# A change to a kernel

A Trainium2 kernel in raw Bass. Each change is traced through the code before it is run; then its result is given, and at the end why.

## The inputs

From the reference program:

~~~python
kernel_name = 'mk_cond_seq_d2_seqx_r4_d69f15'
~~~

The reference program's inputs, by name, type and shape:

~~~text
x: float32 [16, 256, 256]
cond_1024: float32 [16, 256]
condB_cfgscale: float32 [16]
L0_cond_norm_in_w: float32 [256]
L0_cond_pre_w: float32 [256, 256]
L0_cond_harm_w: float32 [256, 16]
L0_cond_harm_b: float32 [256]
L0_cond_style_w: float32 [256, 256]
L0_cond_merge_w: float32 [256, 512]
L0_cond_merge_b: float32 [256]
L0_cond_ffn_w1: float32 [1024, 256]
L0_cond_ffn_b1: float32 [1024]
L0_cond_ffn_w2: float32 [256, 1024]
L0_cond_ffn_b2: float32 [256]
L0_cond_norm_out_w: float32 [256]
L1_cond_W_ada: float32 [256, 256]
L1_cond_b_ada: float32 [256]
L1_cond_ln1_g: float32 [256]
L1_cond_ln1_b: float32 [256]
L1_cond_Wqkv: float32 [3072, 256]
L1_cond_qn_g: float32 [64]
L1_cond_qn_b: float32 [64]
L1_cond_kn_g: float32 [64]
L1_cond_kn_b: float32 [64]
L1_cond_Wout: float32 [256, 1024]
L1_cond_mlp_g: float32 [256]
L1_cond_mlp_b: float32 [256]
L1_cond_Wgate: float32 [8, 256]
L1_cond_fc1s: float32 [8, 1024, 256]
L1_cond_b1s: float32 [8, 1024]
L1_cond_fc2s: float32 [8, 256, 1024]
L1_cond_b2s: float32 [8, 256]
~~~

## The kernel

This version passes the check below. Parts that the changes do not touch are left out, as marked.

~~~python
from contextlib import ExitStack
import numpy as np
import concourse.bass as bass
from concourse import mybir
F32 = mybir.dt.float32
F32R = mybir.dt.float32r
I32 = mybir.dt.int32
U32 = mybir.dt.uint32
ALU = mybir.AluOpType
ACT = mybir.ActivationFunctionType
AX = mybir.AxisListType.X
P = 128
NB, T, D = 16, 256, 256
TT, KT = T // P, D // P
TOKENS = NB * T
# ... lines 16 to 26 left out
def live(b):
    return not isinstance(b, int) or 0 <= b < NB
# ... lines 29 to 46 left out
        self.before = self.base + self.n
# ... lines 48 to 97 left out
def build(nc, a, out):
    top = ExitStack()
    with top:
# ... lines 101 to 108 left out
        x1_rows = nc.dram_tensor("x1_rows", [TOKENS, D], F32).ap()
# ... lines 110 to 126 left out
        norm_sems = sems(mid, "x1_in spread_in spread_out normed_x tr_h out_h a_hi a_lo x1_out")
# ... lines 128 to 133 left out
        first_block(nc, a, exponent, banks, ident, x1_rows, hbias, cols, target_rows, load_attention,
                    (landing, qk_raw, v_raw, center, att_loaded, hi_done, lo_pool), rows_of, sbuf, sems)
        attention(nc, exponent, (landing, o_raw, wgate, hi_done, lo_pool, stored), rows_of, banks, ident, x1_rows, hbias, cols, x2_rows, logit,
# ... lines 137 to 143 left out
def first_block(nc, a, exponent, banks, ident, x1_rows, hbias, cols, target_rows, load_attention, weights, rows_of, sbuf, sems):
    landing, qk_raw, v_raw, center, att_loaded, hi_done, lo_pool = weights
    wq_h, wq_l, x_t, fold, fold_h, fold_l, stats, moment, var_eps, rstd, norm_sems = rows_of
    x1_in, spread_in, spread_out, normed_x, tr_h, out_h, a_hi, a_lo, x1_out = norm_sems
    s = ExitStack()
    with s:
# ... lines 150 to 155 left out
        space, taken = landing[:, :, :].rearrange("p i n -> p (i n)"), 0
        def part(rows, n):
            nonlocal taken
            taken += n
            return space[0:rows, taken - n:taken]
        raw = part(P, 5632)
        cond_t, silu_t, style_w, ada_w = (part(P, KT * n).rearrange("p (k n) -> p k n", k=KT) for n in (NB, NB, D, D))
        harm, harm_w, harm_b = part(16, T), part(16, D), part(P, D)
        trow, tsq, tss, cfg = part(NB, D + 2), part(NB, D), part(NB, 1), part(NB, 1)
        (consts_in, tables_in, biases_in, lo_dve, silu_done, setup_done, hbias_done,
         gate_sum, gate_done, target_sq, target_ready, target_root, row_done, row_out, pre_w_in, merge_w_in, w1_in, w2_in) = sems(
            s, "consts_in tables_in biases_in lo_dve silu_done setup_done hbias_done "
               "gate_sum gate_done target_sq target_ready target_root row_done row_out pre_w_in merge_w_in w1_in w2_in")
        pieces = [(pre_h, pre_l, 0, KT * D, a["pre_w"], KT, pre_w_in), (mrg_h, mrg_l, 512, 2 * KT * D, a["merge_w"], 2 * KT, merge_w_in),
                  (w1_h, w1_l, 1536, KT * F1, a["ffn_w1"], KT, w1_in), (w2_h, w2_l, 3584, F1 // P * D, a["ffn_w2"], F1 // P, w2_in)]
        def load_piece(eng, i):
            _, _, at, n, src, k, arrived = pieces[i]
            eng.dma_start(raw[:, at:at + n].rearrange("p (k n) -> p k n", k=k), src.rearrange("(k p) n -> p k n", p=P)).then_inc(arrived, 16)
        def high_part(eng, i):
            hi, _, at, n, _, _, arrived = pieces[i]
            eng.wait_ge(arrived, 16)
            nc.scalar.activation(hi[:, :, :].rearrange("p k n -> p (k n)"), raw[:, at:at + n], ACT.Copy).then_inc(hi_done, 1)
        def low_part(eng, ops, i):
            hi, lo, at, n, _, _, _ = pieces[i]
            eng.wait_ge(hi_done, i + 1)
            return ops.tensor_tensor(lo[:, :, :].rearrange("p k n -> p (k n)"), raw[:, at:at + n],
                                     hi[:, :, :].rearrange("p k n -> p (k n)").bitcast(F32), ALU.subtract)
        x_again, x_b2, x1 = (sbuf(s, n, [P, TT, D]) for n in ("x_again", "x_b2", "x1"))
        xT = sbuf(s, "xT", [P, KT, T])
        xT_h, xT_l = (sbuf(s, f"xT_{p}", [P, KT, T], F32R) for p in "hl")
        trow_b = sbuf(s, "trow_b", [P, D + 2])
        junk_act, junk = sbuf(s, "junk_act", [P, 2, TT, D]), sbuf(s, "junk", [P, D])
        x_sums, x_root, g_sums, g_root, y_sums, y_root = (sbuf(s, n, [P, TT]) for n in "x_sums x_root g_sums g_root y_sums y_root".split())
        dots, mix, keep = (sbuf(s, n, [P, TT]) for n in ("dots", "mix", "keep"))
        xn = sbuf(s, "xn", [P, TT, D])
        ones = sbuf(s, "ones_row", [1, P])
        xnT = sbuf(s, "xnT", [P, KT, T + 3])
        pair = sbuf(s, "pair", [P, KT, T + 2])
        gf = sbuf(s, "gf", [P, TT, D])
        gfs = sbuf(s, "gfs", [P, TT, D])
        blend = sbuf(s, "blend", [P, TT, D])
        bl_h, bl_l = (sbuf(s, f"bl_{p}", [P, KT, T], F32R) for p in "hl")
        y = sbuf(s, "y", [P, TT, D])
        hn = sbuf(s, "hn", [P, TT, D])
        hT = sbuf(s, "hT", [P, KT, T])
        h_h, h_l = (sbuf(s, f"h_{p}", [P, KT, T], F32R) for p in "hl")
        hid = sbuf(s, "hid", [P, F1 // P, T])
        hid_h, hid_l = (sbuf(s, f"hid_{p}", [P, F1 // P, T], F32R) for p in "hl")
        xn_bank, pre_bank, mrg_bank, out_bank, hn_bank, bl_bank = banks[0], banks[1], banks[2], banks[3], banks[6], banks[7]
        ffn_bank = banks[4:6]
        (exponent_set, x_in, xT_in, row_in, x_squared, x_scaled, x_kept, xn_T, xnT_out, padded, paired, folded, fold_split,
         pre_done, gf_done, gf_squared, dotted, blended, bl_T, bl_hi, bl_lo, xT_hi, xT_lo, mrg_done, y_done, y_squared,
         hn_done, h_T, hT_out, h_split, ffn1_done, gelu_done, hid_hi, hid_lo, ffn2_done, x1_done, x_again_in,
         x_ready, x_rooted, g_ready, g_rooted, y_ready, y_rooted, centered, wq_hi, wv_hi, wq_lo, q_scaled, links) = sems(s, "exponent_set x_in xT_in row_in x_squared x_scaled x_kept xn_T xnT_out padded paired folded fold_split "
                       "pre_done gf_done gf_squared dotted blended bl_T bl_hi bl_lo xT_hi xT_lo mrg_done y_done y_squared "
                       "hn_done h_T hT_out h_split ffn1_done gelu_done hid_hi hid_lo ffn2_done x1_done x_again_in "
                       "x_ready x_rooted g_ready g_rooted y_ready y_rooted centered wq_hi wv_hi wq_lo q_scaled first_links")
        FIRST, LAST = -4, NB
        wq_banks = [banks[i] for i in (0, 1, 2, 6, 0, 1, 2, 6)]
        row_bank = banks[7]
        def at(t, step):
            return isinstance(t, int) and t == step
        def first(b):
            return isinstance(b, int) and b == 0
        def steps(step):
            for t in range(FIRST, LAST + 1):
                step(t)
        with nc.Block() as block:
            @block.sync
            def _(sp):
                def load_x(b):
                    sp.dma_start(x_t[:, :, :], a["x"][bass.ds(b * T, T), :].rearrange("(t p) d -> p t d", p=P)).then_inc(x_in, 16)
                def load_row(b):
                    sp.dma_start(trow_b[:, :], target_rows[bass.ds(b, 1), :].to_broadcast([P, D + 2])).then_inc(row_in, 16)
                load_x(0)
                sp.dma_start(ident[:, :], a["ident"]).then_inc(tables_in, 16)
                sp.dma_start(cols[:, :], a["cols"]).then_inc(tables_in, 16)
                for t, src in ((cond_t, a["cond"].rearrange("(k p) b -> p k b", p=P)),
                               (style_w, a["style_w"].rearrange("(k p) n -> p k n", p=P)), (cfg, a["cfg"]),
                               (harm, a["harm"]), (harm_w, a["harm_w"]), (harm_b, a["harm_b"].unsqueeze(0).to_broadcast([P, D])),
# ... lines 236 to 241 stand in the diff
                        sp.wait_ge(setup_done, 3)
                        sp.wait_ge(gate_sum, 1)
                        sp.wait_ge(hbias_done, 1)
                        load_attention(sp)
                    b = t + 3
                    if live(b) and not at(t, -3):
                        wait(sp, blended, 1, b - 1, 1)
                        load_row(b)
                    b = t
                    if live(b):
                        wait(sp, x_kept, 1, b - 1, 1)
                        sp.dma_start(x_again[:, :, :], a["x"][bass.ds(b * T, T), :].rearrange("(t p) d -> p t d", p=P)).then_inc(x_again_in, 16)
                    b = t + 3
                    if live(b):
                        wait(sp, xT_lo, 1, b - 1, 1)
                        sp.dma_start(xT[:, :, :], a["xT"][bass.ds(b * D, D), :].rearrange("(k p) t -> p k t", p=P)).then_inc(xT_in, 16)
                    if at(t, -3):
                        for tile, src in ((merge_b, a["merge_b"]), (ffn_b2, a["ffn_b2"])):
                            sp.dma_start(tile[:, :], src.unsqueeze(0).to_broadcast([P, D])).then_inc(biases_in, 16)
                        sp.wait_ge(row_done, 1)
                        sp.dma_start(target_rows, trow).then_inc(row_out, 16)
                        sp.wait_ge(row_out, 16)
                    b = t + 5
                    if live(b):
                        wait(sp, x_scaled, 1, b - 1, 1)
                        load_x(b)
                    b = t - 1
                    if live(b):
                        wait(sp, x1_done, 1, b, 1)
                        sp.dma_start(x1_rows[bass.ds(b * T, T), :].rearrange("(t p) d -> p t d", p=P), x1[:, :, :]).then_inc(x1_out, 16)
                    if at(t, NB - 3):
                        sp.wait_ge(x_scaled, NB)
                        sp.wait_ge(x1_out, 16)
                        sp.dma_start(x_t[:, :, :], x1_rows[0:T, :].rearrange("(t p) d -> p t d", p=P)).then_inc(x1_in, 16)
                steps(step)
            @block.tensor
            def _(pe):
                def transposes(bank, src):
                    for k in range(KT):
                        for t in range(TT):
                            last = nc.tensor.transpose(bank[:, k * T + t * P:k * T + (t + 1) * P], src[:, t, k * P:(k + 1) * P], ident[:, :])
                    return last
                def setup_products():
                    pe.wait_ge(consts_in, 16 * 7)
                    for k in range(KT):
                        last = nc.tensor.matmul(banks[3][0:NB, 0:D], cond_t[:, k, :], style_w[:, k, :],
                                                start=(k == 0), stop=(k == KT - 1))
                    last.then_inc(setup_done, 1)
                    for t in range(TT):
                        last = nc.tensor.matmul(banks[4][:, t * D:(t + 1) * D], harm[:, t * P:(t + 1) * P], harm_w, start=True, stop=True)
                    last.then_inc(setup_done, 1)
                def ada_products():
                    pe.wait_ge(silu_done, 1)
                    for m in range(KT):
                        for k in range(KT):
                            last = nc.tensor.matmul(banks[5][:, m * NB:(m + 1) * NB], ada_w[:, k, m * P:(m + 1) * P],
                                                    silu_t[:, k, :], start=(k == 0), stop=(k == KT - 1))
                    last.then_inc(setup_done, 1)
                def pre(b):
                    if first(b):
                        pe.wait_ge(lo_dve, 1)
                    wait(pe, fold_split, 1, b, 1)
                    wait(pe, gf_done, 1, b - 1, 1)
                    for t in range(TT):
                        last = product(nc, pre_bank[:, t * D:(t + 1) * D],
                                       lambda k: (fold_h[:, k, t * P:(t + 1) * P], fold_l[:, k, t * P:(t + 1) * P]),
                                       lambda k: (pre_h[:, k, :], pre_l[:, k, :]), range(KT))
                    last.then_inc(pre_done, 1)
                    if first(b):
                        pe.wait_ge(exponent_set, 2)
                        pe.wait_ge(row_done, 1)
                        nc.tensor.matmul(bl_bank[:, 0:D + 2], ones[:, :], trow[0:1, :], start=True, stop=True).then_inc(setup_done, 1)
                def ffn1(b, g):
                    if first(b):
                        pe.wait_ge(lo_dve, 2)
                        pe.wait_ge(gate_sum, 1)
                        pe.wait_ge(hbias_done, 1)
                    wait(pe, h_split, 1, b, 1)
                    wait(pe, gelu_done, G1, b, g - 1)
                    for m in (2 * g, 2 * g + 1):
# ... lines 322 to 366 left out
                def step(t):
# ... lines 368 to 390 left out
                    if at(t, NB - 1):
                        pe.wait_ge(normed_x, TT)
                        pe.wait_ge(bl_lo, NB)
                        transposes(row_bank, x_t).then_inc(tr_h, 1)
# ... lines 395 to 422 left out
            def _(act):
# ... lines 424 to 440 left out
                def step(t):
# ... lines 442 to 484 left out
                    if live(next_):
                        wait(act, x_in, 16, next_, 16)
                        wait(act, x_rooted, 1, next_ - 1, 1)
                        squares(x_t, junk_act[:, 0, :, :], x_sums).then_inc(x_squared, 1)
# ... lines 489 to 503 left out
                    if at(t, NB - 1):
                        act.wait_ge(tr_h, 1)
# ... lines 506 to 581 left out
            def _(dve):
# ... lines 583 to 594 left out
                def step(t):
# ... lines 596 to 630 left out
                    if at(t, NB - 1):
                        dve.wait_ge(spread_out, 1)
                        for n in range(TT):
                            nc.vector.tensor_scalar(x_t[:, n, :], x_t[:, n, :], moment[:, n, 0:1], rstd[:, n:n + 1], ALU.subtract, ALU.mult).then_inc(normed_x, 1)
# ... lines 635 to 694 left out
                    if live(old):
                        wait(dve, ffn2_done, TT, old, TT)
                        wait(dve, x_kept, 1, old, 1)
                        wait(dve, x1_out, 16, old - 1, 16)
# ... lines 699 to 702 left out
                    if live(next_):
                        wait(dve, x_rooted, 1, next_, 1)
                        wait(dve, xn_T, 1, next_ - 1, 1)
                        for i in range(TT):
                            last = nc.vector.tensor_scalar(xn[:, i, :], x_t[:, i, :], x_root[:, i:i + 1], None, ALU.mult)
                        last.then_inc(x_scaled, 1)
                    if at(t, NB - 2):
                        dve.wait_ge(x1_in, 16)
                        for n in range(TT):
                            last = nc.vector.bn_stats(stats[:, n, :], x_t[:, n, :])
# ... lines 713 to 762 left out
    before = (t, s - 1) if s > 0 else (t - 1, PAIRS - 1)
# ... lines 764 to 778 left out
def attention(nc, exponent, weights, rows_of, banks, ident, x1_rows, hbias, cols, x2_rows, logit, out, a, halves, sbuf, sems):
    landing, o_raw, wgate, wo_hi, wo_lo, (x2_stored, x2n_stored, ew_stored) = weights
    FIRST_HI, FIRST_LO = 4, 1
    wq_h, wq_l, x1, aT, a_h, a_l, stats, moment, var_eps, rstd, norm_sems = rows_of
    x1_in, spread_in, spread_out, normed_x, tr_h, out_h, a_hi, a_lo, x1_out = norm_sems
    s = ExitStack()
    with s:
# ... lines 786 to 796 left out
        qT_h, qT_l, kT_h, kT_l = (sbuf(s, n, [P, 12, T], F32R) for n in ("qT_h", "qT_l", "kT_h", "kT_l"))
# ... lines 798 to 806 left out
        tr, chunk_bank, score_bank, pT_bank, o_bank = banks[0], banks[1:3], banks[3:5], banks[5:7], banks[7]
        (x1_again_in, tr_proj, tr_x2, tr_gates, tr_qk, out_proj, out_x2, out_gates, out_qk,
         qk_hi, qk_lo, chunk_done, chunk_out, summed, rooted, seeded, normed, scored, lowest, exped, inverted, shared, pT_done, pT_act, pT_dve,
         pv_done, o_hi, o_lo, x2_done, ew_piece, out_spread, out_root, out_normed, links) = sems(
            s, "x1_again_in tr_proj tr_x2 tr_gates tr_qk out_proj out_x2 out_gates out_qk "
               "qk_hi qk_lo chunk_done chunk_out summed rooted seeded normed scored lowest exped inverted shared pT_done pT_act pT_dve "
               "pv_done o_hi o_lo x2_done ew_piece out_spread out_root out_normed att_links")
        def first(b):
            return isinstance(b, int) and b == 0
        last_proj = chunk_bank[0], tr
        def proj_bank(b, n):
            return chunk_bank[n] if b < NB - 2 else tr
        def fill_bank(b):
            return score_bank[0] if b >= NB - 2 else tr
        def closing(b):
            return isinstance(b, int) and b == NB - 1
        def o_at(q, its):
            return q + 2 * its if q < 2 else q + 2
        def alone(b, q):
            return (b, q) >= (NB - 2, PAIRS - 2)
        def values_bank(b, q):
            if alone(b, q):
                return (o_bank if q % 2 else chunk_bank[1])[:, 0:T]
            return o_bank[:, q % 2 * T:(q % 2 + 1) * T]
        def result_of(b, q, n):
            return values_bank(b, q) if n == 1 else o_bank[:, :]
        def o_part(o, q, its, n):
            return o[:, o_at(q, its):o_at(q, its) + n, :].rearrange("p k t -> p (k t)")
        def wait_x2(eng, b):
            if closing(b):
                wait(eng, out_proj, TT, b, TT)
            else:
                wait(eng, x2_done, 1, b, 1)
        def block_of(parts, j, its):
            e = QK_ORDER[j]
            part = parts[e % QKC // 2]
            at = 4 + 4 * its if e % 2 else 0
            return part[:, at:at + 4, e // QKC * P:(e // QKC + 1) * P]
        def raw_block(j):
            return raw[:, QK_ORDER[j], :].rearrange("p (m n) -> p m n", m=4)
        drained = {"h": out_h, "x2": out_x2, "gates": out_gates, "qk": out_qk}
        def tr_free(eng, t, name, j):
            at = [f[:2] for f in TR_FILLS].index((name, j))
            while True:
                at -= 1
                if at < 0:
                    at, t = at + len(TR_FILLS), t - 1
                    if isinstance(t, int) and t < -3:
                        return
                n, j, _ = TR_FILLS[at]
                b = t + TR_LAG[n]
                if live(b):
                    eng.wait_ge(drained[n], b * TR_PER[n] + j + 1)
                    return
        def steps(step):
            for t in range(-2, NB + 2):
                step(t, t % 2)
        with nc.Block() as block:
            @block.sync
            def _(sp):
                def piece(tensor, b, odd):
                    return tensor[bass.ds((b - odd) * (P // 8), P // 4), :].rearrange("r (c n) -> (r c) n", n=512)
                def load_piece(b, odd):
                    sp.dma_start(ew_raw[:, :], piece(a[("fc1s", "fc2s")[odd]], b, odd)).then_inc(ew_piece, 16)
                def store_piece(b, odd):
                    wait(sp, ew_piece, 32, b, 32)
                    for n, part in enumerate((ew_h, ew_l)):
                        sp.dma_start(piece(halves[odd * 2 + n], b, odd), part[:, :].bitcast(F32)).then_inc(ew_stored, 16)
                def step(t, odd):
                    if t == -1:
                        sp.wait_ge(x1_out, 16 * NB)
                        load_piece(0, 0)
                    b = t - 2
                    if live(b):
                        wait(sp, out_normed, TT, b, TT)
                        sp.dma_start(x2_rows[bass.ds(b * T, T), :].rearrange("(t p) d -> p t d", p=P), x2n[:, :, :]).then_inc(x2n_stored, 16)
                    b = t - 1
                    if live(b):
                        wait(sp, tr_x2, 1, b - 1, 1)
                        wait(sp, x2_stored, 16, b - 1, 16)
# ... lines 887 to 893 stand in the diff
                        store_piece(t, odd)
                    if live(t) and live(t + 1):
                        load_piece(t + 1, 1 - odd)
                    b = t - 1
                    if live(b):
                        wait_x2(sp, b)
                        sp.dma_start(out[bass.ds(b * T, T), :].rearrange("(t p) d -> p t d", p=P), x2[:, :, :]).then_inc(x2_stored, 16)
                steps(step)
            @block.tensor
            def _(pe):
                def scores(t, s, odd):
                    if s == 0:
                        wait(pe, qk_lo, 8, t, 6)
                    if s == 4:
                        wait(pe, qk_lo, 8, t, 8)
                    wait(pe, exped, H, t, 2 * s)
                    at = s if s < 4 else s + 4 * odd
                    for n in range(TT):
                        for i, (q, k) in enumerate(((qT_h, kT_h), (qT_h, kT_l), (qT_l, kT_h))):
                            for side in range(2):
                                r = slice(side * HD, (side + 1) * HD)
                                mm = nc.tensor.matmul(score_bank[side][:, n * T:(n + 1) * T], q[r, at, n * P:(n + 1) * P],
                                                      k[r, at, :], start=(i == 0), stop=(i == 2))
                                if n == TT - 1 and i == 2:
                                    mm.then_inc(scored, 1)
                def transposes(b, q):
                    wait(pe, pT_act, PAIRS, b, q)
                    wait(pe, pT_dve, PAIRS, b, q)
                    for side in range(2):
                        wait(pe, shared, H, b, 2 * q + side + 1)
                        for m in range(TT):
                            for n in range(TT):
                                last = nc.tensor.transpose(pT_bank[side][:, m * T + n * P:m * T + (n + 1) * P],
                                                           prob[q % 2 * 2 + side][:, n, m * P:(m + 1) * P], ident[:, :])
                        last.then_inc(pT_done, 1)
                def values(b, q, its):
                    wait(pe, pT_act, PAIRS, b, q + 1)
                    wait(pe, pT_dve, PAIRS, b, q + 1)
                    wait(pe, o_lo, PAIRS, b, q - 1 if alone(b, q) else q - q % 2)
                    if (b, q) == (NB - 2, PAIRS - 2):
                        wait(pe, chunk_out, 12, NB - 1, 12)
                    if q == 0:
                        wait(pe, chunk_out, 12, b, 12)
                    for m in range(TT):
                        for side in range(2):
                            h = 2 * q + side
                            last = nc.tensor.matmul(values_bank(b, q)[side * HD:(side + 1) * HD, :], v[its][:, m, h * HD:(h + 1) * HD],
                                                    pT[q % 2 * 2 + side][:, m, :], start=(m == 0), stop=(m == TT - 1))
                    last.then_inc(pv_done, 1)
                def project(b, n, its):
                    wait(pe, o_lo, PAIRS, b, PAIRS)
                    if b < NB - 2:
                        wait(pe, chunk_out, 12, b + 2, 7 + n)
                    else:
                        wait(pe, out_gates, 1, b - 1, 1)
                        wait(pe, out_proj, TT, b, n)
                    if first(b):
                        pe.wait_ge(wo_lo, FIRST_LO + 4)
                    product(nc, proj_bank(b, n)[:, 0:D], lambda k: (o_h[:, o_at(k, its), n * P:(n + 1) * P], o_l[:, o_at(k, its), n * P:(n + 1) * P]),
                            lambda k: (wo_h[:, k, :], wo_l[:, k, :]), range(HW // P)).then_inc(tr_proj, 1)
                def project_last(k, its):
                    wait(pe, o_lo, PAIRS, NB - 1, k + 1)
                    if k == 0:
                        wait(pe, chunk_out, 12, NB - 1, 12)
                        wait(pe, out_proj, TT, NB - 2, TT)
                    for n in range(TT):
                        oh, ol = (o[:, o_at(k, its), n * P:(n + 1) * P] for o in (o_h, o_l))
                        for i, (l, r) in enumerate(((oh, wo_h), (oh, wo_l), (ol, wo_h))):
                            last = nc.tensor.matmul(last_proj[n][:, 0:D], l, r[:, k, :], start=(k == 0 and i == 0),
                                                    stop=(k == PAIRS - 1 and i == 2))
                        if k == PAIRS - 1:
                            last.then_inc(tr_proj, 1)
                def chunk(b, j):
                    n, c = CHUNKS[j]
                    if j == 0:
                        wait(pe, a_hi, 1, b, 1)
                        wait(pe, a_lo, 1, b, 1)
                    wait(pe, chunk_out, 12, b, j - 1)
                    if j in (8, 9):
                        wait(pe, out_proj, TT, b - 2, j - 7)
# ... lines 974 to 977 left out
                def fill(t, i):
# ... lines 979 to 994 left out
                    if name == "h":
# ... lines 996 to 998 left out
                        last.then_inc(tr_h, 1)
# ... lines 1000 to 1028 left out
                        b, q, _ = pair_at(t, s, 1, odd)
                        if live(t):
                            scores(t, s, odd)
                        if live(b):
                            transposes(b, q)
                        fill(t, 2 * s)
                        for c, j in chunks_at(t, s):
                            if live(c):
                                chunk(c, j)
                        if not closing(t):
                            if s in PROJ_PAIRS and live(t - 1):
                                project(t - 1, PROJ_PAIRS.index(s), 1 - odd)
                            fill(t, 2 * s + 1)
                        for b, q, its in values_at(t, s, odd):
                            if live(b):
                                values(b, q, its)
                        if closing(t) and s in PROJ_PAIRS:
                            project(t - 1, PROJ_PAIRS.index(s), 1 - odd)
                        if closing(t) and s >= 4:
                            for k in range(0 if s == 4 else s - 3, s - 2):
                                project_last(k, odd)
                        if closing(t):
                            fill(t, 2 * s + 1)
                steps(step)
            @block.scalar
            def _(act):
                def exps(t, s, sides):
                    for side in sides:
                        at = s % 2 * 2 + side
                        wait(act, lowest, H, t, 2 * s + side + 1)
                        wait(act, pT_done, H, t, 2 * s + side - 3)
                        for n in range(TT):
                            last = nc.scalar.activation(prob[at][:, n, :], score_bank[side][:, n * T:(n + 1) * T], ACT.Exp,
                                                        bias=shift[:, at, n:n + 1], scale=-1.0, accum_out=denom[:, at, n:n + 1])
                        last.then_inc(exped, 1)
                def seeds(b, n):
                    wait(act, rooted, 2 * TT, b, 2 * n + 1)
                    nc.scalar.activation(logs[:, :], ssq[:, n, :], ACT.Ln).then_inc(seeded, 1)
                    wait(act, seeded, 2 * TT, b, 2 * n + 1)
                    wait(act, normed, 8, b - 1, (n + 1) * QKC)
                    nc.scalar.activation(rq[:, n, :], logs[:, :], ACT.Exp, scale=-0.5).then_inc(seeded, 1)
                def empty(b, name, j, its):
                    if name is None or not live(b) or name == "h" and first(b):
                        return
                    if name == "h":
                        wait(act, tr_h, 1, b, 1)
                        wait(act, a_lo, 1, b - 1, 1)
                        for k in range(KT):
                            last = nc.scalar.activation(aT[:, k, :], tr[:, k * T:(k + 1) * T], ACT.Identity,
                                                        bias=hbias[:, k, bass.ds(b, 1)], scale=cols[:, LN1_G + k:LN1_G + k + 1])
                        last.then_inc(out_h, 1)
                    if name == "qk":
                        wait(act, tr_qk, 8, b, j + 1)
                        g = QN_G if QK_ORDER[j] % QKC < 2 else KN_G
                        nc.scalar.activation(raw_block(j), tr[:, :].rearrange("p (m n) -> p m n", m=4), ACT.Identity,
                                             bias=cols[:, g + 1:g + 2], scale=cols[:, g:g + 1]).then_inc(out_qk, 1)
                    if name == "x2":
                        wait(act, tr_x2, 1, b, 1)
                        nc.scalar.activation(x2T[:, :, :].rearrange("p k n -> p (k n)"), fill_bank(b)[:, :], ACT.Copy).then_inc(out_x2, 1)
                    if name == "gates":
                        wait(act, tr_gates, 1, b, 1)
                        nc.scalar.activation(logit[:, bass.ds(b * TT, TT), :], fill_bank(b)[:, 0:TT * E].rearrange("p (n e) -> p n e", n=TT), ACT.Copy).then_inc(out_gates, 1)
                def projected(b, n):
                    wait(act, tr_proj, TT, b, n + 1)
                    wait(act, tr_gates, 1, b - 1, 1)
                    nc.scalar.activation(proj[:, n, :], proj_bank(b, n)[:, 0:D], ACT.Copy).then_inc(out_proj, 1)
                def chunk(b, j, odd):
                    n, c = CHUNKS[j]
                    wait(act, chunk_done, 12, b, j + 1)
                    if c < QKC:
                        e = n * QKC + c
                        wait(act, qk_lo, 8, b - 1, QK_ORDER.index(e) + 1)
                        nc.scalar.activation(raw[:, e, :], chunk_bank[j % 2][:, :], ACT.Copy)
                        wait(act, summed, 8, b, e - 1)
                        nc.scalar.activation(raw_sq[e % 2][:, :], chunk_bank[j % 2][:, :], ACT.Square).then_inc(chunk_out, 1)
                    else:
                        wait(act, pv_done, PAIRS, b - 2, PAIRS)
                        if isinstance(b, int) and b == 1:
                            act.wait_ge(wo_lo, FIRST_LO + 4)
                        nc.scalar.activation(v[1 - odd][:, n, (c - QKC) * 512:(c - QKC + 1) * 512], chunk_bank[j % 2][:, :], ACT.Copy).then_inc(chunk_out, 1)
# ... lines 1109 to 1114 stand in the diff
                    for s in range(PAIRS):
                        if not closing(t) and not closing(t - 1):
                            if s - 1 in PROJ_PAIRS and live(t - 1):
                                projected(t - 1, PROJ_PAIRS.index(s - 1))
                            empty(*fill_at(t, 2 * s - 1), 1 - odd)
                        for b, q, its, n in taken_at(t, s, odd):
                            if live(b):
                                wait(act, pv_done, PAIRS, b, q + n)
                                if q in (0, 2):
                                    wait(act, tr_proj, TT, b - (2 if q == 0 else 1), TT)
                                nc.scalar.activation(o_part(o_h, q, its, n), result_of(b, q, n), ACT.Copy).then_inc(o_hi, n)
                        if closing(t) or closing(t - 1):
                            empty(*fill_at(t, 2 * s - 1), 1 - odd)
                        for n in range(TT):
                            if live(t + 1) and s == SEED_PAIR[n]:
                                seeds(t + 1, n)
                        late = t == LAST_NEAR[0] and s == PAIRS - 1
                        if live(t):
                            exps(t, s, (0,))
                        if not late:
                            empty(*fill_at(t, 2 * s), 1 - odd)
                        if live(t):
                            exps(t, s, (1,))
                        b, q, _ = pair_at(t, s, 1, odd)
                        if live(b):
                            wait(act, pT_done, H, b, 2 * q + 1)
                            wait(act, pv_done, PAIRS, b, q - 1)
                            nc.scalar.activation(pT[q % 2 * 2][:, :, :].rearrange("p m n -> p (m n)"), pT_bank[0][:, :], ACT.Copy).then_inc(pT_act, 1)
                        high_parts(t, s, range(7 if late else 8), odd)
                        if late:
                            empty(*fill_at(t, 2 * s), 1 - odd)
                            high_parts(t, s, (7,), odd)
                        for c, j in chunks_at(t, s):
                            if live(c):
                                chunk(c, j, odd)
                        if closing(t) and s in PROJ_PAIRS:
                            projected(t - 1, PROJ_PAIRS.index(s))
                        for q in range(4):
                            if t == -1 and s == WOUT_HIGH_PAIR[q]:
                                nc.scalar.activation(flat(wo_h[:, :, :])[:, q * 512:(q + 1) * 512], flat(o_raw)[:, q * 512:(q + 1) * 512], ACT.Copy).then_inc(wo_hi, 1)
                        if live(t) and s == PIECE_PAIRS[0]:
                            wait(act, ew_piece, 32, t, 16)
                            wait(act, ew_stored, 32, t - 1, 32)
                            nc.scalar.activation(ew_h[:, :], ew_raw[:, :], ACT.Copy).then_inc(ew_piece, 8)
                steps(step)
            @block.gpsimd
            def _(pool):
                def norm(b, i):
                    for n in range(TT):
                        c = i - NORM_SLOT[n]
                        if live(b) and 0 <= c < QKC:
                            if c == 0:
                                wait(pool, rooted, 2 * TT, b, 2 * n + 2)
                            e = QK_ORDER[n * QKC + c]
                            part, c = raw[:, e, :].rearrange("p (h d) -> p h d", h=8), e % QKC
                            nc.gpsimd.tensor_tensor(part, part, rq[:, n, c * 8:(c + 1) * 8].unsqueeze(2).to_broadcast([P, 8, HD]), ALU.mult).then_inc(normed, 1)
                def low_parts(b, odd, s, place):
                    for j in range(8):
                        if live(b) and LOW_PLACE[j] == (s, place):
                            wait(pool, qk_hi, 8, b, j + 1)
                            nc.gpsimd.tensor_tensor(block_of((qT_l, kT_l), j, 1 - odd), raw_block(j),
                                                    block_of((qT_h, kT_h), j, 1 - odd).bitcast(F32), ALU.subtract).then_inc(qk_lo, 1)
                def divide(t, s, side):
                    at = s % 2 * 2 + side
                    wait(pool, inverted, H, t, 2 * s + side + 1)
                    nc.gpsimd.tensor_tensor(prob[at][:, :, :], prob[at][:, :, :], share[:, at, :].unsqueeze(2).to_broadcast([P, TT, T]),
                                            ALU.mult).then_inc(shared, 1)
                def step(t, odd):
                    far, new, old = t + 2, t + 1, t - 1
                    for s in range(PAIRS):
                        norm(new, 2 * s)
                        if not first(new):
                            low_parts(new, odd, s, 0)
                        if live(t - 2) and s == OUT_ROOT_PAIR:
                            wait(pool, out_spread, 1, t - 2, 1)
                            nc.gpsimd.tensor_tensor(out_rstd[:, :], out_var[:, :], exponent[:, :].to_broadcast([P, TT]), ALU.pow).then_inc(out_root, 1)
                        if live(t + 3) and s == ROOT_PAIR:
                            wait(pool, spread_in, 1, t + 3, 1)
                            nc.gpsimd.tensor_tensor(rstd[:, :], var_eps[:, :], exponent[:, :].to_broadcast([P, TT]), ALU.pow).then_inc(spread_out, 1)
                        if live(old) and not closing(old) and s == X2_PAIR:
# ... lines 1195 to 1210 left out
            def _(dve):
                link = Links(dve, links)
                def chains(t, i, spot):
# ... lines 1214 to 1230 left out
                    if live(next_) and 0 <= k < TT:
                        wait(dve, x1_in, 16, next_, 16)
# ... lines 1233 to 1845 left out
~~~

## The check

Each version is built for the chip and then run in the instruction-level simulator with its race detector on. The run must end, and the outputs must be finite and agree with the reference within bounds. A version can fail by a data race, a semaphore race, a deadlock, NaN or inf, wrong values, a read of memory that it has not written, or a refusal by the build. The simulator fills memory that was never written with NaN and refuses most reads of bytes that still belong to an earlier tile.

## Change 1, to the kernel above

~~~diff
--- before.py
+++ after.py
@@ -236,6 +236,10 @@
                                (ada_w, a["W_ada"].rearrange("(k p) n -> p k n", p=P))):
                     sp.dma_start(t, src).then_inc(consts_in, 16)
                 def step(t):
+                    if at(t, NB):
+                        sp.wait_ge(tr_h, 1)
+                        sp.wait_ge(x1_out, 32)
+                        sp.dma_start(x_t[:, :, :], x1_rows[T:2 * T, :].rearrange("(t p) d -> p t d", p=P)).then_inc(x1_in, 16)
                     if at(t, 1):
                         sp.wait_ge(lo_pool, 1)
                         sp.wait_ge(lo_dve, 3)
@@ -887,7 +891,7 @@
                         wait(sp, out_normed, TT, b - 1, TT)
                         sp.dma_start(x2[:, :, :], x1_rows[bass.ds(b * T, T), :].rearrange("(t p) d -> p t d", p=P)).then_inc(x1_again_in, 16)
                     b = t + 3
-                    if live(b):
+                    if live(b) and b > 1:
                         wait(sp, tr_h, 1, b - 1, 1)
                         sp.dma_start(x1[:, :, :], x1_rows[bass.ds(b * T, T), :].rearrange("(t p) d -> p t d", p=P)).then_inc(x1_in, 16)
                     if live(t):
@@ -1109,6 +1113,8 @@
                 def high_parts(t, s, js, odd):
                     for j in js:
                         if live(t + 1) and HIGH_PAIR[j] == s:
+                            if t == -1 and j == 0:
+                                act.wait_ge(x1_out, 16 * NB)
                             wait(act, out_qk, 8, t + 1, j + 1)
                             nc.scalar.activation(block_of((qT_h, kT_h), j, 1 - odd), raw_block(j), ACT.Copy).then_inc(qk_hi, 1)
                 def step(t, odd):
~~~

### Trace

1. Hunks in order.
- Hunk 1: first_block's sync step at t = NB = 16 gains waits `tr_h >= 1` and `x1_out >= 32`, then a DMA of `x1_rows[256:512]` into `x_t` with `x1_in` += 16.
- Hunk 2: attention's sync load into `x1` is skipped for b = t + 3 = 1. Its wait `wait(sp, tr_h, 1, 0, 1)` goes with it.
- Hunk 3: ScalarE in attention waits `x1_out >= 16 * NB` = 256 before the first high part at t = -1, j = 0.

2. Names and shapes. `rows_of` unpacks its third entry as `x_t` in first_block and `x1` in attention, so both are one tile. The new pattern has the form of the batch 0 load, `x1_rows[0:T, :]`, shifted by 256 rows: [128, 2, 256] fp32, rows 256 to 511 of 4096. Plain copy on SP, same dtype. The removed load had the same source, destination and increment.

3. `x1_in` counts. At t = 13 the batch 0 load gives 16, awaited by `dve.wait_ge(x1_in, 16)` at t = 14. The new load gives 32. Attention loads b = 2 at t = -1 (48) up to b = 15 at t = 12 (256). `wait(dve, x1_in, 16, next_, 16)` therefore still sees 16·(next_+1); the body of `wait` is left out, and this reading follows from its uses. Can two loads share the count in flight? The new one waits `tr_h >= 1`, which follows `normed_x >= TT`, which DVE issues after its wait on 16. The b = 2 load waits `tr_h >= 2`, from the batch 1 transposes. Both sides are separated by a full count.

4. Overwrite of `x_t`. Readers of batch 0: `bn_stats` at t = 14, the in-place `tensor_scalar` at t = 15 (`normed_x` += 1 each, 2 in all), and `transposes(row_bank, x_t).then_inc(tr_h, 1)` behind `pe.wait_ge(normed_x, TT)`. The increment sits on the last transpose; the Trainium skill, "TensorE: Matmul & The Clock Gate", states that matmuls start and end in program order. The new `sp.wait_ge(tr_h, 1)` is the same condition the removed load carried, so the write follows every reader.

5. Deadlock? SP blocks at the head of step 16 until PE's step 15 transposes. Those need `normed_x` and `bl_lo >= NB`. What SP still issues after the new wait: in step 16, b = 19, 16, 19, 21 are dead, leaving only b = t - 1 = 15, the store of `x1` behind `x1_done`. DVE's `wait(dve, x1_out, 16, old - 1, 16)` needs at most old - 1 = 14, the store issued at t = 15, value 240. Nothing ahead of `tr_h` needs store 15, so no cycle forms.

6. The source rows. Store b is issued at t = b + 1; batch 1 writes rows 256 to 511 at t = 2. Is `x1_out >= 32` proof that those rows landed? Store b+1 waits on `x1_done` for b+1, produced by DVE after `wait(dve, x1_out, 16, b, 16)` (the increment itself is in lines left out). So only one store is in flight at a time, and 32 means stores 0 and 1 are complete.

7. Can different increments meet the wait for 32? At t = 16 the value is 224 to 240, with store 14 possibly in flight. SP has by then waited `x1_done` for b = 14, which carries DVE's observation `x1_out >= 224`. The value 32 is reached only by store 1, since store 2 is issued after DVE saw 32. One increment alone meets the wait, and 32 is a full multiple of 16.

8. The last store. In attention `sp.wait_ge(x1_out, 16 * NB)` at t = -1 is unchanged and precedes `load_piece(0, 0)` and the loads into `x2`. At t = -2 SP formerly did only the b = 1 load and now does nothing. No `x1_out` wait was attached to that load, so none is lost. The new `act.wait_ge(x1_out, 256)` is met by store 15, issued in first_block with no dependence on attention; it only adds order before `qT_h`/`kT_h` are written over memory first_block released.

9. A load in flight across the block end. `x_t` and `x1_in` come from outside first_block's `s`, so neither is released there. The reader in attention sits behind `wait(dve, x1_in, 16, next_, 16)`, 32 for batch 1. Lines 1214 to 1230 and 1233 on, which hold the rest of that chain, are left out.

10. Weighing. No certain fault appears. The riskiest new access is the write of `x_t` at t = 16, closed by `sp.wait_ge(tr_h, 1)`, with its DRAM read closed by `sp.wait_ge(x1_out, 32)`. A remaining possibility is a semaphore complaint on `x1_out` or `x1_in`, which steps 3 and 7 do not support. The forecast is a pass.

Verdict before the run: it passes the check (chance of passing: 80 in 100).

### Result

The version passed the check. It also gave the right result on a Trainium2 chip.

## Why change 1 passed

A near version failed with a data race:

~~~text
RaceCondition: Single-core race (core 0)
WRITE(kT_h) without proper synchronization with prior op READ(x1) that updates x1_out to 256, but this WRITE only waited on x1_out >= 240. The prior op is SDMA packets on HWDGE queue of SP (qSPDynamicHW) engines 0,1,2,3,4,5,6,7,8,9,10,11,12,13,14,15 (#97 on engine 0).
Prior Instruction I-236 :  SP DMACopy wait:S[x1_done]>=16 out=[dt.float32@x1_rows_set+983040:[[256, 128], [32768, 2], [1, 256]]] in=[dt.float32@x1_set:[[512, 128], [256, 2], [1, 256]]] queue=qSPDynamicHW mode=Copy oob_is_err=True cce_op=AluOpType.bypass single_packet=False ant_dge_precooked=True  update:S[x1_out]+=16
[cut]
~~~

From that version to this one:

~~~diff
--- before.py
+++ after.py
@@ -1114,4 +1114,6 @@
                     for j in js:
                         if live(t + 1) and HIGH_PAIR[j] == s:
+                            if t == -1 and j == 0:
+                                act.wait_ge(x1_out, 16 * NB)
                             wait(act, out_qk, 8, t + 1, j + 1)
                             nc.scalar.activation(block_of((qT_h, kT_h), j, 1 - odd), raw_block(j), ACT.Copy).then_inc(qk_hi, 1)
~~~

The weak place is first_block's own tile `x1`, allocated with `sbuf(s, ...)` and released when that block ends. Its last store, batch 15 (offset 983040 = 15·256·256, `x1_done>=16`), can still be reading it when attention writes `kT_h`; the message names this pair, I-236 against WRITE(kT_h). The rule comes from the message: the write must follow `x1_out` reaching 256. The near version carried only 240, matching `wait(dve, x1_out, 16, old - 1, 16)` at old = 15.

`act.wait_ge(x1_out, 16 * NB)` closes it. It precedes the j = 0 high part at t = -1, and ScalarE's queue is strict FIFO. The low parts in `low_parts` follow through `qk_hi`.

The earlier kernel had no such wait. Its protection was likely the batch 1 load, issued on SP after store 15. The Trainium skill, "DMA: Bandwidth & Descriptors", states that on one queue of one engine a later descriptor's completion implies the earlier one finished reading, so `x1_in` at 32 covered the store. The change issues that load before store 15. The chain from `x1_in` to ScalarE lies partly in left-out lines (not run separately). The chip run gave the right result; the near version on a chip was not run.

The trace in hindsight. The forecast was right, but the deciding line was undervalued. Step 8 saw that the new wait orders `qT_h`/`kT_h` writes over released memory, yet said "so none is lost" and "it only adds order". The first is true as worded, since the removed load carried no `x1_out` wait, but it overlooks the order that the load's own completion likely gave. The second is misleading: the added order is required, since without it the write had 240 where 256 is needed. Step 10 called the `x_t` write "the riskiest new access"; the near run puts the risk on the `kT_h` write against store 15. The counts in steps 3, 5 and 7 (32, 48, 256, 240, 224) recount correctly. Steps 3, 6, 7 and 9 rested on left-out lines; `x1_done>=16` and 240 in the message fit the reading of `wait`. The pass settles the semaphore doubt for the checker.

To carry over. When a DMA is moved ahead of the last store of a block, check whether later writers of that store's released source tile relied on the moved DMA's completion, and find an explicit wait for the store's full count (here `x1_out` at 256) before the first reuse.
